# A change to a kernel

A Trainium2 kernel in Tile for eight cores. Each change is traced through the code before it is run; then its result is given, and at the end why.

## The inputs

From the reference program:

~~~python
kernel_name = 'mk_seq_postln_d1_jaxref_r2_4bfdb3'
_drawn_inputs = setup_float32
def setup_float32(seed: int=0):
    np.random.seed(seed)
    _w = jnp.asarray
    def _L0_attn_setup():
        import jax, jax.numpy as jnp
        import numpy as np
        NUM_HEADS = 16
        HIDDEN = 512
        HEAD = HIDDEN // NUM_HEADS
        key = jax.random.key(0)
        k1, k2 = jax.random.split(key)
        embeddings = jax.random.normal(k1, (4, 1024, HIDDEN), dtype=jnp.float32)
        w_qkv = jax.random.normal(k2, (HIDDEN, 3 * HIDDEN), dtype=jnp.float32) * (1.0 / np.sqrt(HIDDEN))
        return {'embeddings': embeddings, 'w_qkv': w_qkv}
    _L0_attn_in = _L0_attn_setup()
    def _L0_ffn_setup():
        import jax, jax.numpy as jnp
        import numpy as np
        BLOCK = 16
        _GRID = jnp.array([0.0, 0.5, 1.0, 1.5, 2.0, 3.0, 4.0, 6.0], dtype=jnp.float32)
        _MID = jnp.array([0.25, 0.75, 1.25, 1.75, 2.5, 3.5, 5.0], dtype=jnp.float32)
        def fp4_quant_dequant(x):
            shape = x.shape
            xb = x.reshape(shape[:-1] + (shape[-1] // BLOCK, BLOCK))
            scale = jnp.max(jnp.abs(xb), axis=-1, keepdims=True) / 6.0
            scale = jnp.maximum(scale, jnp.float32(1e-12))
            xn = xb / scale
            idx = jnp.searchsorted(_MID, jnp.abs(xn))
            q = _GRID[idx] * jnp.sign(xn) * scale
            return q.reshape(shape)
        def fp4_linear(x, w):
            xq = fp4_quant_dequant(x)
            wq = fp4_quant_dequant(w)
            return jnp.einsum('bsk,nk->bsn', xq, wq)
        key = jax.random.key(0)
        k1, k2, k3, k4 = jax.random.split(key, 4)
        H, I = (512, 1408)
        x = jax.random.normal(k1, (4, 2048, H), dtype=jnp.float32)
        w_gate = jax.random.normal(k2, (I, H), dtype=jnp.float32) * 0.02
        w_up = jax.random.normal(k3, (I, H), dtype=jnp.float32) * 0.02
        w_down = jax.random.normal(k4, (H, I), dtype=jnp.float32) * 0.02
        return {'x': x, 'w_gate': w_gate, 'w_up': w_up, 'w_down': w_down}
    _L0_ffn_in = _L0_ffn_setup()
    _d = {'L0_attn_embeddings': _L0_attn_in['embeddings'], 'L0_attn_w_qkv': _L0_attn_in['w_qkv'], 'L0_ffn_w_gate': _L0_ffn_in['w_gate'], 'L0_ffn_w_up': _L0_ffn_in['w_up'], 'L0_ffn_w_down': _L0_ffn_in['w_down']}
    _x0 = _d['L0_attn_embeddings']
    _d['L0_attn_embeddings'] = jax.random.normal(jax.random.fold_in(jax.random.key(0), 1), (8, 1024, 512), dtype=_x0.dtype)
    del _x0
    return _d
def setup_float32(seed=0):
    import zlib
    import numpy as np
    out = dict(_drawn_inputs(seed))
    spreads = {}
    factors = {}
    for name, (base, spread) in spreads.items():
        noise = np.random.default_rng([zlib.crc32(name.encode()), seed]).standard_normal(out[name].shape)
        drawn = base * np.exp(spread * noise) if base else spread * noise
        out[name] = jnp.asarray(drawn.astype(out[name].dtype))
    for name, factor in factors.items():
        out[name] = (out[name] * factor).astype(out[name].dtype)
    return out
def setup_inputs():
    return {k: jnp.asarray(v).astype(jnp.bfloat16) for k, v in setup_float32(0).items()}
~~~

## The kernel

This version passes the check below.

~~~python
import numpy as np
import concourse.tile as tile
from concourse import mybir, masks
BF = mybir.dt.bfloat16
F32 = mybir.dt.float32
I32 = mybir.dt.int32
I16 = mybir.dt.int16
ALU = mybir.AluOpType
ACTF = mybir.ActivationFunctionType
AX = mybir.AxisListType
S, H, NH, D, I = 1024, 512, 16, 32, 1408
NT, KT = S // 128, H // 128
NB_I, NB_H = I // 16, H // 16
R = 8
IS, DS = I // R, H // R
GU = KT * IS
SH = 2 * GU + 11 * DS
CH = (8, 3)
CB = (0, 8)
KSPLIT = ((0, 4, 8, 12, 16), (0, 8, 16))
MAGIC32 = 1.5 * 2.0**22
ATT_SCALE = 1.0 / np.sqrt(np.float32(H)).item()
def input_shard_spec():
    ax = ("core_a", "core_b", "hbm")
    return {
        "L0_attn_embeddings": (ax, None, None),
        "L0_ffn_w_gate": (ax, None),
        "L0_ffn_w_up": (ax, None),
        "L0_ffn_w_down": (ax, None),
    }
def kernel(tc: tile.TileContext, ins: dict, outs: list) -> None:
    nc = tc.nc
    x_d = ins["L0_attn_embeddings"]
    wqkv_d = ins["L0_attn_w_qkv"]
    wg_d, wu_d, wd_d = ins["L0_ffn_w_gate"], ins["L0_ffn_w_up"], ins["L0_ffn_w_down"]
    out_d = outs[0]
    V, A, PE, G = nc.vector, nc.scalar, nc.tensor, nc.gpsimd
    from contextlib import ExitStack
    with ExitStack() as es:
        const = es.enter_context(tc.sbuf_pool(name="const", bufs=1))
        wtmp = es.enter_context(tc.sbuf_pool(name="wtmp", bufs=1))
        ov = es.enter_context(tc.sbuf_pool(name="ov", bufs=1))
        pp = es.enter_context(tc.sbuf_pool(name="pp", bufs=8))
        work = es.enter_context(tc.sbuf_pool(name="work", bufs=2))
        stat = es.enter_context(tc.sbuf_pool(name="stat", bufs=4))
        ps_sc = es.enter_context(tc.psum_pool(name="ps_sc", bufs=2))
        ps_av = es.enter_context(tc.psum_pool(name="ps_av", bufs=1))
        ps_gu = es.enter_context(tc.psum_pool(name="ps_gu", bufs=1))
        ps_m = es.enter_context(tc.psum_pool(name="ps_m", bufs=1))
        ident = const.tile([128, 128], BF, name="ident")
        masks.make_identity(nc, ident[:])
        x_sb = const.tile([128, NT, H], BF, name="x_sb")
        wqkv = const.tile([128, KT, 3 * H], BF, name="wqkv")
        xT = const.tile([128, KT, S], BF, name="xT")
        qT = const.tile([128, 2, 4, S], BF, name="qT")
        qmask = const.tile([128, 2], F32, name="qmask")
        kT = const.tile([128, 4, S], BF, name="kT")
        v_sb = const.tile([128, NT, NH, D + 1], BF, name="v_sb")
        w_mine = const.tile([128, SH], BF, name="w_mine")
        w_gu = const.tile([128, R, 2 * GU], BF, name="w_gu")
        w_dn = const.tile([128, R, 11 * DS], BF, name="w_dn")
        w_raw = wtmp.tile([88, 4, H], BF, name="w_raw")
        wd_raw = wtmp.tile([64, I], BF, name="wd_raw")
        wq_v = wqkv_d[:, :].rearrange("(t p) c -> p t c", p=128)
        xv = x_d[0, :, :].rearrange("(t p) c -> p t c", p=128)
        def load_w(part):
            nc.sync.dma_start(out=wqkv[:, :, part * H:(part + 1) * H], in_=wq_v[:, :, part * H:(part + 1) * H])
        def load_x(t):
            nc.sync.dma_start(out=x_sb[:, t:t + 2, :], in_=xv[:, t:t + 2, :])
        load_x(0)
        load_x(2)
        load_w(1)
        load_x(4)
        load_x(6)
        load_w(0)
        load_w(2)
        nc.sync.dma_start(out=w_raw[:, 0:2, :], in_=wg_d[:, :].rearrange("(a p) c -> p a c", p=88))
        nc.sync.dma_start(out=w_raw[:, 2:4, :], in_=wu_d[:, :].rearrange("(a p) c -> p a c", p=88))
        nc.sync.dma_start(out=wd_raw[:], in_=wd_d[:, :])
        V.memset(v_sb[:, :, :, D:D + 1], 1.0)
        V.memset(qmask[:], 0.0)
        for w in range(2):
            for a in range(2):
                r0 = 64 * a + 32 * w
                V.memset(qmask[r0:r0 + 32, w:w + 1], 1.0)
        def bc(ap, n):
            return ap.unsqueeze(2).broadcast_to([ap.shape[0], ap.shape[1], n])
        def x_transpose(t):
            pool, tag = ((ps_m, "m"), (ps_gu, "gu0"), (ps_gu, "gu1"), (ps_av, "av"))[t % 4]
            pt = pool.tile([128, KT, 128], BF, name="xtp", tag=tag)
            for k in range(KT):
                PE.transpose(pt[:, k, :], x_sb[:, t, k * 128:(k + 1) * 128], ident[:])
            dst = xT[:, :, t * 128:(t + 1) * 128]
            if t % 2:
                A.copy(dst, pt[:])
            else:
                V.tensor_copy(dst, pt[:])
        gu_n = [0]
        def gu_tag():
            gu_n[0] += 1
            return "gu%d" % (gu_n[0] % 2)
        def qk_proj(part, hq, th):
            ps = ps_gu.tile([128, 512], F32, name="qkp", tag=gu_tag())
            c0 = part * H + hq * 128
            ts = slice(th * 512, (th + 1) * 512)
            for k in range(KT):
                PE.matmul(ps[:], lhsT=wqkv[:, k, c0:c0 + 128], rhs=xT[:, k, ts],
                          start=(k == 0), stop=(k == KT - 1))
            if part == 1:
                A.copy(kT[:, hq, ts], ps[:])
            else:
                A.mul(qT[:, 0, hq, ts], ps[:], qmask[:, 0:1])
                A.mul(qT[:, 1, hq, ts], ps[:], qmask[:, 1:2])
        def v_proj(t):
            ps = ps_gu.tile([128, 512], F32, name="vp", tag=gu_tag())
            for k in range(KT):
                PE.matmul(ps[:], lhsT=xT[:, k, t * 128:(t + 1) * 128], rhs=wqkv[:, k, 2 * H:3 * H],
                          start=(k == 0), stop=(k == KT - 1))
            V.tensor_copy(v_sb[:, t, :, 0:D], ps[:].rearrange("p (h d) -> p h d", d=D))
        def quant_weights(raw, P, nb, half, tag, bufs):
            am = wtmp.tile([P, nb], F32, name="w_am", tag="w_am" + tag, bufs=bufs)
            sc = wtmp.tile([P, nb], F32, name="w_sc", tag="w_sc" + tag, bufs=bufs)
            inv = wtmp.tile([P, nb], F32, name="w_inv", tag="w_inv" + tag, bufs=bufs)
            off = {"d": (0, 5632), "g": (11264, 15360)}[tag]
            t = ov.tile([P, nb, 16], F32, name="w_t", tag="w_t" + tag, bufs=bufs, offset=off[0])
            a = ov.tile([P, nb, 16], F32, name="w_a", tag="w_a" + tag, bufs=bufs, offset=off[1])
            r3 = raw.rearrange("p (b k) -> p b k", k=16)
            V.tensor_reduce(out=am[:], in_=r3, op=ALU.max, axis=AX.X, apply_absolute_value=True)
            V.tensor_scalar(sc[:], am[:], 1.0 / 6.0, 1e-12, op0=ALU.mult, op1=ALU.max)
            V.reciprocal(inv[:], sc[:])
            V.tensor_scalar(inv[:], inv[:], 1.0 - 2.0**-22, None, op0=ALU.mult)
            if half:
                V.tensor_scalar(sc[:], sc[:], 0.5, None, op0=ALU.mult)
            yield
            V.tensor_tensor(out=t[:], in0=r3, in1=bc(inv[:], 16), op=ALU.mult)
            V.tensor_scalar(a[:].bitcast(I32), t[:].bitcast(I32), 0x7F800000, None, op0=ALU.bitwise_and)
            V.tensor_scalar(a[:], a[:], 1.0, MAGIC32, op0=ALU.max, op1=ALU.mult)
            V.tensor_tensor(out=t[:], in0=t[:], in1=a[:], op=ALU.add)
            G.tensor_tensor(out=t[:], in0=t[:], in1=a[:], op=ALU.subtract)
            return t, sc
        def gather(dst, src):
            with tc.collective(replica_groups=[list(range(8))], shared_outs=[dst[:]], sems=1) as cc:
                (recv,) = cc.sems
                inc = cc.remote_dma_broadcast_einops(dst[:], src, remote_sem=recv, repeat="R p f -> S p R f")
                cc.wait_inc(recv, inc, acquire=[dst[:]])
        def weights():
            pend = []
            def gu_out(m, wq):
                ps = ps_m.tile([128, KT, IS], BF, name="wtp", tag="m")
                for k in range(KT):
                    for a in range(2):
                        PE.transpose(ps[:, k, a * 88:(a + 1) * 88],
                                     wq[:, a, 4 * k:4 * (k + 1), :].rearrange("p k b -> p (k b)"), ident[0:88, 0:88])
                dst = w_mine[:, m * GU:(m + 1) * GU].rearrange("p (t f) -> p t f", t=KT)
                src = ps[:].rearrange("p t (b k) -> p t b k", k=16)
                for c in range(2):
                    n = CH[c]
                    A.copy(dst[:, :, 16 * CB[c]:16 * (CB[c] + n)].rearrange("p t (k b) -> p t b k", b=n),
                           src[:, :, CB[c]:CB[c] + n, :])
            wqs = [wtmp.tile([88, 2, 16, NB_H], BF, name="wgu_q", tag="wgu_q%d" % m) for m in range(2)]
            for j in range(4):
                m, a = j // 2, j % 2
                t, sc = yield from quant_weights(w_raw[:, j, :], 88, NB_H, False, "g", 2)
                G.tensor_tensor(out=wqs[m][:, a, :, :].rearrange("p k b -> p b k"), in0=t[:], in1=bc(sc[:], 16), op=ALU.mult)
                yield
            wq = wtmp.tile([64, I], BF, name="wd_q")
            t, sc = yield from quant_weights(wd_raw[:], 64, NB_I, True, "d", 1)
            gu_out(0, wqs[0])
            t4 = t[:].rearrange("p (r b) k -> p r b k", r=R)
            s4 = sc[:].rearrange("p (r b) -> p r b", r=R)
            yield
            gu_out(1, wqs[1])
            gather(w_gu, w_mine[:, 0:2 * GU])
            yield
            yield
            for c in range(2):
                n = CH[c]
                o = wq[:, 128 * CB[c]:128 * (CB[c] + n)].rearrange("p (k r b) -> p r b k", r=R, b=n)
                for b in range(n):
                    V.tensor_tensor(out=o[:, :, b, :], in0=t4[:, :, CB[c] + b, :],
                                    in1=bc(s4[:, :, CB[c] + b], 16), op=ALU.mult)
            yield
            yield
            ps = ps_m.tile([128, 11, DS], BF, name="wdp", tag="m")
            for j in range(11):
                PE.transpose(ps[:, j, :], wq[:, j * 128:(j + 1) * 128], ident[0:64, 0:64])
            A.copy(w_mine[:, 2 * GU:].rearrange("p (j n) -> p j n", n=DS), ps[:])
            gather(w_dn, w_mine[:, 2 * GU:])
        def scores(t, hp, half):
            hq, w = hp // 2, hp % 2
            sc = ps_sc.tile([128, 2, 512], F32, name="sc", tag="sc")
            for j in range(4):
                kt = half * 4 + j
                for a in range(2):
                    PE.matmul(sc[:, a, j * 128:(j + 1) * 128], lhsT=kT[64 * a:64 * a + 64, hq, kt * 128:(kt + 1) * 128],
                              rhs=qT[64 * a:64 * a + 64, w, hq, t * 128:(t + 1) * 128], start=True, stop=True)
            p = pp.tile([128, 2, 512], BF, name="p", tag="p")
            A.activation(p[:], sc[:], ACTF.Exp, scale=ATT_SCALE)
            return p
        def attn_av(t, hp, ps_pair, av, y):
            for a in range(2):
                h = (hp // 2) * 4 + (hp % 2) + 2 * a
                hl = h % 8
                for kt in range(NT):
                    PE.matmul(av[:, hl, :], lhsT=ps_pair[kt // 4][:, a, (kt % 4) * 128:(kt % 4 + 1) * 128],
                              rhs=v_sb[:, kt, h, :], start=(kt == 0), stop=(kt == NT - 1))
            if hp % 4 == 3:
                g = hp // 4
                rd = stat.tile([128, 8], F32, name="rd", tag="rd")
                cx = work.tile([128, 8, D], BF, name="cx", tag="cx")
                V.reciprocal(rd[:], av[:, :, D])
                V.tensor_tensor(out=cx[:], in0=av[:, :, 0:D], in1=bc(rd[:], D), op=ALU.mult)
                (V if t == NT - 1 else G).tensor_tensor(out=y[:, g * 256:(g + 1) * 256], in0=cx[:].rearrange("p h d -> p (h d)"),
                                in1=x_sb[:, t, g * 256:(g + 1) * 256], op=ALU.add)
        def ln_stats(y, n, last):
            st = stat.tile([128, 6], F32, name="st", tag="st" + n)
            mv = stat.tile([128, 2], F32, name="mv", tag="mv" + n)
            vh = stat.tile([128, 1], F32, name="vh", tag="vh" + n)
            r = stat.tile([128, 1], F32, name="r", tag="r" + n)
            b = stat.tile([128, 1], F32, name="b", tag="b" + n)
            V.bn_stats(st[:], y)
            V.bn_aggr(mv[:], st[:])
            V.tensor_scalar(vh[:], mv[:, 1:2], 1e-5, -0.5, op0=ALU.add, op1=ALU.mult)
            V.tensor_scalar(r[:].bitcast(I32), vh[:].bitcast(I32), 1, None, op0=ALU.logical_shift_right)
            V.tensor_scalar(r[:].bitcast(I32), r[:].bitcast(I32), -1.0, float(0x5F3759DF - 0x400000 + 0x40000000),
                            op0=ALU.mult, op1=ALU.add)
            eng = V if last else G
            for _ in range(2):
                eng.tensor_scalar(b[:], r[:], r[:], vh[:], op0=ALU.mult, op1=ALU.mult)
                eng.tensor_scalar(r[:], b[:], 1.5, r[:], op0=ALU.add, op1=ALU.mult)
            return mv, r
        def ln_apply(y, outp, mv, r):
            V.tensor_scalar(outp, y, mv[:, 0:1], r[:], op0=ALU.subtract, op1=ALU.mult)
        def quant_act(src_kb, nb, mul, tag, last, sub_eng):
            m1 = work.tile([128, nb], F32, name="m1", tag="m1" + tag)
            V.tensor_reduce(out=m1[:], in_=src_kb.rearrange("p k b -> p b k"), op=ALU.max, axis=AX.X, apply_absolute_value=True)
            sf = work.tile([128, nb], F32, name="sf", tag="sf" + tag)
            ivb = work.tile([128, nb], BF, name="ivb", tag="ivb" + tag)
            scb = work.tile([128, nb], BF, name="scb", tag="scb" + tag)
            V.tensor_scalar(sf[:], m1[:], 1.0 / 6.0, 1e-12 * mul, op0=ALU.mult, op1=ALU.max)
            with nc.allow_low_precision(reason="scale rounded to bf16 as the data it multiplies"):
                V.reciprocal(ivb[:], sf[:])
            G.tensor_copy(scb[:], sf[:])
            yield
            t = work.tile([128, 16, nb], BF, name="qt", tag="qt" + tag)
            e = work.tile([128, 16, nb], BF, name="qe", tag="qe" + tag)
            kb = lambda ap: ap.unsqueeze(1).broadcast_to([128, 16, nb])
            V.tensor_tensor(out=t[:], in0=src_kb, in1=kb(ivb[:]), op=ALU.mult)
            V.tensor_scalar(e[:].bitcast(I16), t[:].bitcast(I16), 0x7F80, None, op0=ALU.bitwise_and)
            V.tensor_scalar(e[:], e[:], 1.0, 96.0, op0=ALU.max, op1=ALU.mult)
            V.tensor_tensor(out=t[:], in0=t[:], in1=e[:], op=ALU.add)
            (V if last else sub_eng).tensor_tensor(out=t[:], in0=t[:], in1=e[:], op=ALU.subtract)
            q = work.tile([128, 16, nb], BF, name="qq", tag="qq" + tag)
            (V if last else G).tensor_tensor(out=q[:], in0=t[:], in1=kb(scb[:]), op=ALU.mult)
            return q[:].rearrange("p k b -> p (k b)")
        def ffn(t, y):
            last = t == NT - 1
            def to(step):
                while now[0] < step and not (last or state["drain"]):
                    now[0] += 1
                    yield
                now[0] = max(now[0], step)
            now = [0]
            yield from to(1)
            x1 = work.tile([128, H], BF, name="x1", tag="x1", bufs=3)
            mv, r = ln_stats(y[:], "a", last)
            yield from to(3)
            ln_apply(y[:], x1[:], mv, r)
            xq = yield from quant_act(x1[:].rearrange("p (b k) -> p k b", k=16), NB_H, 1.0, "x", last, G)
            now[0] += 1
            yield from to(13)
            pt = ps_m.tile([128, KT, 128], BF, name="xqp", tag="m")
            xqT = work.tile([128, KT, 128], BF, name="xqT", tag="xqT")
            for k in range(KT):
                PE.transpose(pt[:, k, :], xq[:, k * 128:(k + 1) * 128], ident[:])
            V.tensor_copy(xqT[:], pt[:])
            yield from to(15)
            hT = work.tile([128, 11, 128], BF, name="hT", tag="hT")
            hcs = [work.tile([128, 16, R * n], BF, name="h", tag="h%d" % n) for n in CH]
            hqs = {}
            def finish(u):
                c, k0, k1, ps, N = u
                th = work.tile([128, 256], BF, name="th", tag="th")
                sg = work.tile([128, 256], BF, name="sg", tag="sg")
                A.activation(th[:, 0:N], ps[:, 0, 0:N], ACTF.Tanh, scale=0.5)
                return th, sg
            def finish2(u, th, sg):
                c, k0, k1, ps, N = u
                V.scalar_tensor_tensor(out=sg[:, 0:N], in0=th[:, 0:N], scalar=1.0, in1=ps[:, 0, 0:N], op0=ALU.add, op1=ALU.mult)
                V.tensor_tensor(out=hcs[c][:, k0:k1, :].rearrange("p k b -> p (k b)"), in0=sg[:, 0:N],
                                in1=ps[:, 1, 0:N], op=ALU.mult)
            def quant_h(c):
                hqs[c] = yield from quant_act(hcs[c][:], R * CH[c], 2.0, "h%d" % c, last, V)
            def transpose_h(c):
                n = CH[c]
                pt2 = ps_m.tile([128, 8, 128], BF, name="hp", tag="m")
                for j in range(n):
                    PE.transpose(pt2[:, j, :], hqs[c][:, j * 128:(j + 1) * 128], ident[:])
                A.copy(hT[:, CB[c]:CB[c] + n, :], pt2[:, 0:n, :])
            fin = side = None
            for c in range(2):
                n = CH[c]
                nb = R * n
                for k0, k1 in zip(KSPLIT[c], KSPLIT[c][1:]):
                    N = (k1 - k0) * nb
                    ps = ps_gu.tile([128, 2, 256], F32, name="gu", tag=gu_tag())
                    for m in range(2):
                        if fin:
                            finish2(*fin)
                            if fin[0][0] == 0 and c == 1:
                                side = quant_h(0)
                                next(side)
                            fin = None
                        elif side:
                            next(side, None)
                            side = None
                        for k in range(KT):
                            off = m * GU + k * IS + 16 * CB[c] + k0 * n
                            PE.matmul(ps[:, m, 0:N].rearrange("p (k r b) -> p k r b", k=k1 - k0, r=R), lhsT=xqT[:, k, :],
                                      rhs=w_gu[:, :, off:off + (k1 - k0) * n].rearrange("p r (k b) -> p k r b", b=n),
                                      start=(k == 0), stop=(k == KT - 1))
                        if m == 0:
                            yield
                            now[0] += 1
                    fin = ((c, k0, k1, ps, N),) + finish((c, k0, k1, ps, N))
                    yield
                    now[0] += 1
            finish2(*fin)
            if side:
                next(side, None)
            yield from quant_h(1)
            now[0] += 1
            yield from to(28)
            transpose_h(0)
            yield from to(31)
            transpose_h(1)
            yield from to(43)
            pd = ps_gu.tile([128, R, DS], F32, name="pd", tag=gu_tag())
            for j in range(11):
                if j in (3, 6, 9):
                    yield from to(now[0] + 1)
                PE.matmul(pd[:], lhsT=hT[:, j, :], rhs=w_dn[:, :, j * DS:(j + 1) * DS],
                          start=(j == 0), stop=(j == 10))
            yield from to(47)
            z = work.tile([128, H], BF, name="z", tag="z")
            V.tensor_tensor(out=z[:], in0=pd[:].rearrange("p r n -> p (r n)"), in1=x1[:], op=ALU.add)
            o = work.tile([128, H], BF, name="o", tag="o")
            mv, r = ln_stats(z[:], "b", last)
            yield from to(49)
            ln_apply(z[:], o[:], mv, r)
            every = ov.tile([128, R, H], BF, name="every", tag="every", bufs=2, offset=0)
            gather(every, o[:])
            nc.sync.dma_start(out=out_d[:, t * 128:(t + 1) * 128, :].rearrange("r p c -> p r c"), in_=every[:])
        E = mybir.EngineType
        es.enter_context(tc.manual_schedule(engines={E.PE, E.Activation, E.DVE}))
        for t in range(4):
            x_transpose(t)
        qk_proj(1, 0, 0)
        for t in range(4, 8):
            x_transpose(t)
        qk_proj(0, 0, 0)
        qk_proj(1, 0, 1)
        gens = [weights()]
        state = {"drain": False}
        pending = []
        jobs = []
        for qd in range(1, 4):
            jobs += [(qk_proj, 1, qd, 0), (qk_proj, 1, qd, 1), (qk_proj, 0, qd, 0)]
        vj = [(v_proj, t) for t in range(NT)]
        jobs = jobs[0:3] + vj[0:5] + vj[5:8] + jobs[3:6] + jobs[6:9] + [(qk_proj, 0, qd, 1) for qd in range(4)]
        def flush(lag):
            while len(pending) > lag:
                t, hp, pair = pending.pop(0)
                if hp == 0:
                    state["y"] = work.tile([128, H], BF, name="y", tag="y")
                if hp % 4 == 0:
                    state["av"] = ps_av.tile([128, 8, D + 1], F32, name="av", tag="av")
                attn_av(t, hp, pair, state["av"], state["y"])
                if hp == 7:
                    gens.append(ffn(t, state["y"]))
        def filler(s, ab):
            def job():
                if jobs:
                    j = jobs.pop(0)
                    j[0](*j[1:])
            job()
            if ab:
                flush(3 if s < 6 else 2 if s == 6 else 1)
            for g in list(gens):
                if next(g, "end") == "end":
                    gens.remove(g)
            job()
        for s in range(8 * NT):
            t, hp = s // 8, s % 8
            pair = []
            for half in range(2):
                pair.append(scores(t, hp, half))
                filler(s, half) if half == 0 else None
            pending.append((t, hp, pair))
            filler(s, 1)
        flush(0)
        state["drain"] = True
        while gens:
            for g in list(gens):
                if next(g, "end") == "end":
                    gens.remove(g)
~~~

## The check

Each version is built for the chip and then run in the instruction-level simulator with its race detector on. The run must end, and the outputs must be finite and agree with the reference within bounds. A version can fail by a data race, a semaphore race, a deadlock, NaN or inf, wrong values, a read of memory that it has not written, or a refusal by the build. The simulator fills memory that was never written with NaN and refuses most reads of bytes that still belong to an earlier tile. Tile gives a tile its slot at its first write; tiles of one tag take their slots in the order in which the code first writes them, while other ready work may be reordered; a deadlock over slots is found when the kernel is built.

## Change 1, to the kernel above

~~~diff
--- before.py
+++ after.py
@@ -78,6 +78,8 @@
         nc.sync.dma_start(out=w_raw[:, 2:4, :], in_=wu_d[:, :].rearrange("(a p) c -> p a c", p=88))
         nc.sync.dma_start(out=wd_raw[:], in_=wd_d[:, :])
         V.memset(v_sb[:, :, :, D:D + 1], 1.0)
+        mhalf = const.tile([128, 1], F32, name="mhalf")
+        V.memset(mhalf[:], -0.5)
         V.memset(qmask[:], 0.0)
         for w in range(2):
             for a in range(2):
@@ -96,9 +98,13 @@
             else:
                 V.tensor_copy(dst, pt[:])
         gu_n = [0]
+        open_units = {}
         def gu_tag():
             gu_n[0] += 1
-            return "gu%d" % (gu_n[0] % 2)
+            tag = "gu%d" % (gu_n[0] % 2)
+            if tag in open_units:
+                open_units.pop(tag)()
+            return tag
         def qk_proj(part, hq, th):
             ps = ps_gu.tile([128, 512], F32, name="qkp", tag=gu_tag())
             c0 = part * H + hq * 128
@@ -215,23 +221,15 @@
         def ln_stats(y, n, last):
             st = stat.tile([128, 6], F32, name="st", tag="st" + n)
             mv = stat.tile([128, 2], F32, name="mv", tag="mv" + n)
-            vh = stat.tile([128, 1], F32, name="vh", tag="vh" + n)
             r = stat.tile([128, 1], F32, name="r", tag="r" + n)
-            b = stat.tile([128, 1], F32, name="b", tag="b" + n)
             V.bn_stats(st[:], y)
             V.bn_aggr(mv[:], st[:])
-            V.tensor_scalar(vh[:], mv[:, 1:2], 1e-5, -0.5, op0=ALU.add, op1=ALU.mult)
-            V.tensor_scalar(r[:].bitcast(I32), vh[:].bitcast(I32), 1, None, op0=ALU.logical_shift_right)
-            V.tensor_scalar(r[:].bitcast(I32), r[:].bitcast(I32), -1.0, float(0x5F3759DF - 0x400000 + 0x40000000),
-                            op0=ALU.mult, op1=ALU.add)
-            eng = V if last else G
-            for _ in range(2):
-                eng.tensor_scalar(b[:], r[:], r[:], vh[:], op0=ALU.mult, op1=ALU.mult)
-                eng.tensor_scalar(r[:], b[:], 1.5, r[:], op0=ALU.add, op1=ALU.mult)
+            G.tensor_scalar(r[:], mv[:, 1:2], 1e-5, None, op0=ALU.add)
+            G.tensor_tensor(out=r[:], in0=r[:], in1=mhalf[:], op=ALU.pow)
             return mv, r
         def ln_apply(y, outp, mv, r):
             V.tensor_scalar(outp, y, mv[:, 0:1], r[:], op0=ALU.subtract, op1=ALU.mult)
-        def quant_act(src_kb, nb, mul, tag, last, sub_eng):
+        def quant_act(src_kb, nb, mul, tag, fast, sub_eng):
             m1 = work.tile([128, nb], F32, name="m1", tag="m1" + tag)
             V.tensor_reduce(out=m1[:], in_=src_kb.rearrange("p k b -> p b k"), op=ALU.max, axis=AX.X, apply_absolute_value=True)
             sf = work.tile([128, nb], F32, name="sf", tag="sf" + tag)
@@ -249,14 +247,18 @@
             V.tensor_scalar(e[:].bitcast(I16), t[:].bitcast(I16), 0x7F80, None, op0=ALU.bitwise_and)
             V.tensor_scalar(e[:], e[:], 1.0, 96.0, op0=ALU.max, op1=ALU.mult)
             V.tensor_tensor(out=t[:], in0=t[:], in1=e[:], op=ALU.add)
-            (V if last else sub_eng).tensor_tensor(out=t[:], in0=t[:], in1=e[:], op=ALU.subtract)
+            (V if fast() else sub_eng).tensor_tensor(out=t[:], in0=t[:], in1=e[:], op=ALU.subtract)
             q = work.tile([128, 16, nb], BF, name="qq", tag="qq" + tag)
-            (V if last else G).tensor_tensor(out=q[:], in0=t[:], in1=kb(scb[:]), op=ALU.mult)
+            (V if fast() else G).tensor_tensor(out=q[:], in0=t[:], in1=kb(scb[:]), op=ALU.mult)
             return q[:].rearrange("p k b -> p (k b)")
         def ffn(t, y):
             last = t == NT - 1
+            def fast():
+                return last or state["drain"]
+            early = 0 if t < 5 else 14
+            T_XT, T_U = (11, 13) if t < 6 else (7, 8)
             def to(step):
-                while now[0] < step and not (last or state["drain"]):
+                while now[0] < step and not fast():
                     now[0] += 1
                     yield
                 now[0] = max(now[0], step)
@@ -266,15 +268,15 @@
             mv, r = ln_stats(y[:], "a", last)
             yield from to(3)
             ln_apply(y[:], x1[:], mv, r)
-            xq = yield from quant_act(x1[:].rearrange("p (b k) -> p k b", k=16), NB_H, 1.0, "x", last, G)
+            xq = yield from quant_act(x1[:].rearrange("p (b k) -> p k b", k=16), NB_H, 1.0, "x", fast, G)
             now[0] += 1
-            yield from to(13)
-            pt = ps_m.tile([128, KT, 128], BF, name="xqp", tag="m")
+            yield from to(T_XT)
+            pt = ps_gu.tile([128, KT, 128], BF, name="xqp", tag=gu_tag())
             xqT = work.tile([128, KT, 128], BF, name="xqT", tag="xqT")
             for k in range(KT):
                 PE.transpose(pt[:, k, :], xq[:, k * 128:(k + 1) * 128], ident[:])
             V.tensor_copy(xqT[:], pt[:])
-            yield from to(15)
+            yield from to(T_U)
             hT = work.tile([128, 11, 128], BF, name="hT", tag="hT")
             hcs = [work.tile([128, 16, R * n], BF, name="h", tag="h%d" % n) for n in CH]
             hqs = {}
@@ -289,11 +291,21 @@
                 V.scalar_tensor_tensor(out=sg[:, 0:N], in0=th[:, 0:N], scalar=1.0, in1=ps[:, 0, 0:N], op0=ALU.add, op1=ALU.mult)
                 V.tensor_tensor(out=hcs[c][:, k0:k1, :].rearrange("p k b -> p (k b)"), in0=sg[:, 0:N],
                                 in1=ps[:, 1, 0:N], op=ALU.mult)
+            def closer(tag, u, th, sg):
+                done = []
+                def close():
+                    if not done:
+                        done.append(1)
+                        if open_units.get(tag) is close:
+                            del open_units[tag]
+                        finish2(u, th, sg)
+                open_units[tag] = close
+                return close
             def quant_h(c):
-                hqs[c] = yield from quant_act(hcs[c][:], R * CH[c], 2.0, "h%d" % c, last, V)
+                hqs[c] = yield from quant_act(hcs[c][:], R * CH[c], 2.0, "h%d" % c, fast, V)
             def transpose_h(c):
                 n = CH[c]
-                pt2 = ps_m.tile([128, 8, 128], BF, name="hp", tag="m")
+                pt2 = ps_gu.tile([128, 8, 128], BF, name="hp", tag=gu_tag())
                 for j in range(n):
                     PE.transpose(pt2[:, j, :], hqs[c][:, j * 128:(j + 1) * 128], ident[:])
                 A.copy(hT[:, CB[c]:CB[c] + n, :], pt2[:, 0:n, :])
@@ -303,10 +315,11 @@
                 nb = R * n
                 for k0, k1 in zip(KSPLIT[c], KSPLIT[c][1:]):
                     N = (k1 - k0) * nb
-                    ps = ps_gu.tile([128, 2, 256], F32, name="gu", tag=gu_tag())
+                    tag = gu_tag()
+                    ps = ps_gu.tile([128, 2, 256], F32, name="gu", tag=tag)
                     for m in range(2):
                         if fin:
-                            finish2(*fin)
+                            fin[1]()
                             if fin[0][0] == 0 and c == 1:
                                 side = quant_h(0)
                                 next(side)
@@ -319,34 +332,35 @@
                             PE.matmul(ps[:, m, 0:N].rearrange("p (k r b) -> p k r b", k=k1 - k0, r=R), lhsT=xqT[:, k, :],
                                       rhs=w_gu[:, :, off:off + (k1 - k0) * n].rearrange("p r (k b) -> p k r b", b=n),
                                       start=(k == 0), stop=(k == KT - 1))
-                        if m == 0:
+                        if m == 0 and not state["drain"]:
                             yield
                             now[0] += 1
-                    fin = ((c, k0, k1, ps, N),) + finish((c, k0, k1, ps, N))
+                    u = (c, k0, k1, ps, N)
+                    fin = (u, closer(tag, u, *finish(u)))
                     yield
                     now[0] += 1
-            finish2(*fin)
+            fin[1]()
             if side:
                 next(side, None)
             yield from quant_h(1)
             now[0] += 1
-            yield from to(28)
+            yield from to(26)
             transpose_h(0)
-            yield from to(31)
+            yield from to(29)
             transpose_h(1)
-            yield from to(43)
-            pd = ps_gu.tile([128, R, DS], F32, name="pd", tag=gu_tag())
+            yield from to(41 - early)
+            pd = ps_m.tile([128, R, DS], F32, name="pd", tag="m")
             for j in range(11):
                 if j in (3, 6, 9):
                     yield from to(now[0] + 1)
                 PE.matmul(pd[:], lhsT=hT[:, j, :], rhs=w_dn[:, :, j * DS:(j + 1) * DS],
                           start=(j == 0), stop=(j == 10))
-            yield from to(47)
+            yield from to(45 - early)
             z = work.tile([128, H], BF, name="z", tag="z")
             V.tensor_tensor(out=z[:], in0=pd[:].rearrange("p r n -> p (r n)"), in1=x1[:], op=ALU.add)
             o = work.tile([128, H], BF, name="o", tag="o")
             mv, r = ln_stats(z[:], "b", last)
-            yield from to(49)
+            yield from to(47 - early)
             ln_apply(z[:], o[:], mv, r)
             every = ov.tile([128, R, H], BF, name="every", tag="every", bufs=2, offset=0)
             gather(every, o[:])
~~~

### Trace

1. The hunks, in order.
 (a) New const tile `mhalf` [128,1] F32, set to -0.5 by VectorE.
 (b) `open_units` dict; `gu_tag()` now closes an open unit before it hands out its tag (PSUM tags gu0, gu1).
 (c) `ln_stats`: tiles `vh`, `b` and the bit-trick Newton loop go; two GpSimd ops on `r` replace them, the second with `ALU.pow`.
 (d) `quant_act` takes a callable `fast`.
 (e) `ffn`: `fast()`, `early`, `T_XT`, `T_U`; step constants change.
 (f) `xqp` and `hp` move from tag "m" to gu tags; `pd` moves from gu to "m".
 (g) `closer` wraps `finish2`; the m == 0 yield is skipped in drain.

2. Is `mhalf` written before its read, under that name? `V.memset(mhalf[:], -0.5)` stands in the prologue, and `in1=mhalf[:]` is first read in the first `ffn`. Tile orders VectorE to GpSimd. The tile sits in `const` with bufs=1 and is never released early. Closed.

3. Arithmetic of `ln_stats`. The old code computed vh = -0.5(var+eps) and iterated r = r(1.5 + r·r·vh), which converges to (var+eps)^-0.5. The new code is r = var + 1e-5, then r^-0.5. The base is positive, so no NaN. Same quantity, without the Newton residual.

4. Operands. All are [128,1] F32 in SBUF, so the bar on GpSimd touching PSUM does not apply. The second op reads `r` that the first wrote. The Trainium skill warns that consecutive Pool instructions are no barrier between Q7 cores, but every core reads only its own partitions here, and Tile adds the wait. In place over equal patterns is harmless. Whether GpSimd's two-tensor form takes `pow` the Trainium skill does not say; nothing printed refuses it. This remains an unproved point.

5. PSUM space. ps_sc: 2 × 2 banks; av 1056 B, 1 bank; gu0, gu1, m one each: 8 banks. `pd` is 8·64·4 = 2048 B, one bank; `hp` is 8·128·2 = 2048 B; `xqp` 1024 B. No bank is added. SBUF gains one tiny const and loses the `vh` and `b` slots.

6. When do the generators run? Number fillers f = 2s + half, 0..127. At lag 1, hp 7 of t is flushed at filler(8t+8, 1), so ffn(t) starts at f = 16t+17: t=3 at 65, t=4 at 81, t=5 at 97, t=6 at 113. ffn(7) is appended by `flush(0)` after f=127. The 21 projection jobs, about four per s, end near s=5, and `weights()` after about 15 yields, before the first ffn. So gu tags and "m" are then used by ffn alone.

7. Visit numbers. `now` equals the yields so far. For t<6: `xqp` at 11, units at 13,15,...,23 (m=1 one visit later), last close at 25, `quant_h(1)` ends at 26, `hp` at 26 and 29, `pd` at 41 for t<5, `z` at 45, `o` at 47.

8. Could a second tile take a gu tag between a unit's m=0 and m=1, when no closer is registered yet? That would be a slot cycle, since PE is in manual order. It needs two `gu_tag()` calls in that gap. The previous ffn's calls at 26 and 29 fall on visits 10 and 13 of the next, and the older generator runs first in `gens`. Visit 10 precedes `xqp`; at 13 `hp` is written and copied before unit 0. No call falls inside a gap for t≤5.

9. For t=6 the units are at 8,10,12,14. Say unit 0 is on X, open after visit 9. At 10, t=5's `hp` takes Y, then unit 1 gets X: the closer emits `finish2` of unit 0 first. At 12, unit 1 is followed by unit 2 on Y, and `fin[1]()` closes unit 1. At 13, t=5's `hp` takes X, already closed, while unit 2 sits half done on Y: one call only, on the other tag. At 14, unit 3 gets Y, where unit 2 is open and is closed first. No cycle.

10. Does `pd` on the single slot "m" overlap with another `pd`? t=3: f 106..110. t=4: starts 122, `z` at 126. For t=5, 41-14 = 27, which would mean f=124, inside t=4's accumulation. But `to(29)` comes first and `now` is already 29, so `pd` starts at visit 29, f = 126. In that filler t=4 runs first and emits `z`, the last reader, and only then does t=5 write its `pd`. The suspicion closes on the generator order, with no spare filler.

11. Drain. After f=127 t=5 has emitted j = 0..5. Round 1: t=4 applies its norm and gathers; t=5 finishes j = 6..10, `z`, `o` without yielding; t=6 emits m=1 of unit 3; t=7 does its stats and the first half of its quantization. `pd` of t=6 comes later, so "m" is free.

12. Round 2: t=6 unit 4 closes unit 3, starts `quant_h(0)`, and with the yield skipped steps it again at m=1, so `hqs[0]` is set. t=7's `xqp` takes the other tag, free; its unit 0 then asks for unit 4's tag and closes it first. Round 3: t=6 unit 5 calls `fin[1]()`, a no-op by `done`. t=7 unit 1 closes unit 0. Round 5: t=6's second `hp` lands on t=7 unit 2's tag and closes it; t=7's later `fin[1]()` is again a no-op. Every `finish2` runs once.

13. Is `hcs[c]` complete before `quant_act` reads it? `fin[1]()` either emits the last `finish2` or finds it emitted, and `next(side)` follows. Yes.

14. `th` has two slots. A finish n would wait on unit n-2's reader. At most one unit per tag is open, and `gu_tag()` closes the tag that n takes; calls alternate, so n-2 is closed by then. `sg` is first written inside `finish2`, beside its reader.

15. Other lifetimes: `x1` lives visits 3..45 with three slots, reused 48 later. `hT` 26..44 with two slots, reused 32 later. `xqT` spans 11..24. All pass. Early closing writes a disjoint `k0:k1` slice.

16. Accumulation flags: m=1's `start` clears the bank's bits, but m=0's group is complete and its data stays, and `pd` is one group. `fast` changes only the engine of bf16 SBUF ops, so values hold.

17. Forecast: no cycle, unwritten read or wrong value found. The riskiest new access is t=5's `pd` in "m" at f=126, closed by t=4's `z` running earlier in that filler. The residual doubt is `ALU.pow` on GpSimd, which would be a build refusal. A pass is expected.

Verdict before the run: it passes the check (chance of passing: 88 in 100).

### Result

The version passed the check.

## Why change 1 passed

A near version deadlocked:

~~~text
concourse.bass_interp.DeadlockException: Deadlock detected!
Tile gu_4359 (needed by I-4360, InstMatmult from kernel.py::317) is waiting for a slot of tag 'gu0' of pool 'ps_gu' (bufs=1); all of that tag's slots are held by gu_4325.
If the tiles on a line above must be live at the same time, raise bufs= for their tag or give some of them another tag.
Core 0, ins I-4361, InstMatmult from kernel.py::317 deadlocked waiting for instruction I-4360, InstMatmult from kernel.py::317 to start in instruction I-4361
Core 0, ins I-4362, InstMatmult from kernel.py::317 deadlocked waiting for instruction I-4361, InstMatmult from kernel.py::317 to start in instruction I-4362
[cut]
~~~

From that version to this one:

~~~diff
--- before.py
+++ after.py
@@ -99,7 +99,11 @@
                 V.tensor_copy(dst, pt[:])
         gu_n = [0]
+        open_units = {}
         def gu_tag():
             gu_n[0] += 1
-            return "gu%d" % (gu_n[0] % 2)
+            tag = "gu%d" % (gu_n[0] % 2)
+            if tag in open_units:
+                open_units.pop(tag)()
+            return tag
         def qk_proj(part, hq, th):
             ps = ps_gu.tile([128, 512], F32, name="qkp", tag=gu_tag())
@@ -288,4 +292,14 @@
                 V.tensor_tensor(out=hcs[c][:, k0:k1, :].rearrange("p k b -> p (k b)"), in0=sg[:, 0:N],
                                 in1=ps[:, 1, 0:N], op=ALU.mult)
+            def closer(tag, u, th, sg):
+                done = []
+                def close():
+                    if not done:
+                        done.append(1)
+                        if open_units.get(tag) is close:
+                            del open_units[tag]
+                        finish2(u, th, sg)
+                open_units[tag] = close
+                return close
             def quant_h(c):
                 hqs[c] = yield from quant_act(hcs[c][:], R * CH[c], 2.0, "h%d" % c, fast, V)
@@ -302,8 +316,9 @@
                 for k0, k1 in zip(KSPLIT[c], KSPLIT[c][1:]):
                     N = (k1 - k0) * nb
-                    ps = ps_gu.tile([128, 2, 256], F32, name="gu", tag=gu_tag())
+                    tag = gu_tag()
+                    ps = ps_gu.tile([128, 2, 256], F32, name="gu", tag=tag)
                     for m in range(2):
                         if fin:
-                            finish2(*fin)
+                            fin[1]()
                             if fin[0][0] == 0 and c == 1:
                                 side = quant_h(0)
@@ -318,11 +333,12 @@
                                       rhs=w_gu[:, :, off:off + (k1 - k0) * n].rearrange("p r (k b) -> p k r b", b=n),
                                       start=(k == 0), stop=(k == KT - 1))
-                        if m == 0:
+                        if m == 0 and not state["drain"]:
                             yield
                             now[0] += 1
-                    fin = ((c, k0, k1, ps, N),) + finish((c, k0, k1, ps, N))
+                    u = (c, k0, k1, ps, N)
+                    fin = (u, closer(tag, u, *finish(u)))
                     yield
                     now[0] += 1
-            finish2(*fin)
+            fin[1]()
             if side:
                 next(side, None)
~~~

The easiest place to break is the second drain round, with ffn(6) and ffn(7) interleaved on the single-slot tags gu0 and gu1. `gu_tag()` alternates: ffn(6)'s unit 4 takes one tag, ffn(7)'s `xqp` the other, and ffn(7)'s unit 0 then asks for unit 4's tag.

In the near version `if m == 0:` always yielded, so unit 4 had only its m=0 matmuls emitted. Its m=1 matmuls came later on PE, whose written order `manual_schedule` keeps. Unit 0's first matmul waited for a slot whose holder needed PE work behind it.

The ids agree. After gu_4325 come 2 `finish2` operations, 8 ids for the first half of `quant_h(0)`, 4 matmuls, 9 ids for ffn(7)'s second quantization half, 7 for `xqp` and `xqT`, and 3 for `hT` and the two `hcs` tiles. The next id is gu_4359, and its matmul is I-4360.

Now `if m == 0 and not state["drain"]:` emits both halves together, and `open_units.pop(tag)()` emits the holder's `finish2` before the taker's matmul. The deciding rule, from the message and the code, is that the holder's remaining accesses must not stand behind the taker on an in-order engine. Either edit alone is not run.

The trace in hindsight. The forecast was right. Step 12 decided it: it names unit 4, ffn(7)'s `xqp` on the other tag, and unit 0 closing unit 4 first, with the m=1 half already emitted because the yield is skipped. That is the collision in the near version's message. Two statements in the trace are false for t=5, without harm. Step 8 says that no call falls inside a gap for t≤5, but ffn(6)'s `xqp` call at f = 113+7 = 120 falls between the m=0 and m=1 halves of ffn(5)'s unit 5, at f = 97+23 = 120 and 121. It is one call on the other tag, whose unit 4 is already closed. At f = 121 ffn(6)'s unit 0 then takes unit 5's tag and closes it, so ffn(5)'s last close is at visit 24, not at 25 as step 7 says. The rest of the recount agrees: 21 jobs, ffn starts at 65, 81, 97 and 113, and ffn(5)'s `pd` at 97+29 = 126, the filler in which ffn(4) emits `z` at 81+45. The result settles step 4's open point, `ALU.pow` on GpSimd, for the build and the simulator only; the chip was not run. It also bears out step 10's shared use of tag "m".

To carry over. When interleaved generators share single-slot PSUM tags under a manual order, list the tag calls through the drain rounds. Check that each holder's remaining matmuls and reads are emitted before the next taker's first write.
